# A change to a kernel

A Trainium2 kernel in Tile for eight cores. Each change is traced through the code before it is run; then its result is given, and at the end why.

## The kernel

This version passes the check below. Parts that the changes do not touch are left out, as marked.

~~~python
import math
import ml_dtypes
import numpy as np
import concourse.bass as bass
import concourse.tile as tile
from concourse import mybir
from concourse.libnrt import ArmIdentity
from concourse.kernels.custom_comms.operand import get_peer_info
F32 = mybir.dt.float32
F16 = mybir.dt.float16
I32 = mybir.dt.int32
BF = mybir.dt.bfloat16
AF = mybir.ActivationFunctionType
OP = mybir.AluOpType
ENG = mybir.EngineType
GROUPS = [list(range(8))]
D = 128
HID = 192
NT = 4
# ... lines 20 to 41 stand in the diff
    t[:, 128:256] = np.triu(np.ones((128, 128)), 1)
    t[:, 256:288] = np.tile(np.arange(8) - 16, 4)[None, :]
    return t.astype(ml_dtypes.bfloat16)
def _consts_16():
    return np.eye(128, dtype=np.float16)
def _consts_f():
    t = np.zeros((128, 296), np.float32)
    t[:, 0:8] = np.arange(8)[None, :] * 128 + np.arange(128)[:, None] - 2048
    t[:, 8:40] = np.tile(np.arange(8, 0, -1), 4)[None, :]
    t[:, 40:168] = np.eye(128)
    t[:, 168:296] = np.eye(128) - 1.0 / 128
    return t
def kernel(tc, ins, outs):
    nc = tc.nc
    x_in = ins["L0_attn_x"]
    Wi, conv_w, conv_b = ins["L0_attn_Wi"], ins["L0_attn_conv_w"], ins["L0_attn_conv_b"]
    Wg, bg, fb, Wo = ins["L0_attn_Wg"], ins["L0_attn_bg"], ins["L0_attn_forget_base"], ins["L0_attn_Wo"]
    cent, ln_g, ln_b = ins["L0_ffn_centroids"], ins["L0_ffn_ln_g"], ins["L0_ffn_ln_b"]
    w1, b1, w2, b2 = ins["L0_ffn_w1"], ins["L0_ffn_b1"], ins["L0_ffn_w2"], ins["L0_ffn_b2"]
    c_in, wmod_in = ins["L0_c"], ins["L0_wmod"]
    out = outs[0]
    core_d = nc.inline_tensor(_core_table(), name="core_c")
    cb_d = nc.inline_tensor(_consts_b(), name="consts_b")
    c16_d = nc.inline_tensor(_consts_16(), name="consts_16")
    iota_d = nc.inline_tensor((np.arange(1024) - 2048).astype(np.float16).reshape(1, 1024), name="iota_c")
    cf_d = nc.inline_tensor(_consts_f(), name="consts_f")
    sb_cm = tc.sbuf_pool(name="sb", bufs=1)
    ps_cm = tc.psum_pool(name="ps", bufs=1)
    with sb_cm as sb, ps_cm as ps, tc.manual_schedule(engines={ENG.PE, ENG.DVE, ENG.Activation, ENG.Pool}):
        V, A, T, G = nc.vector, nc.scalar, nc.tensor, nc.gpsimd
        def S(shape, dt, name):
# ... lines 73 to 86 stand in the diff
        wi = S([128, 4, D], BF, "wi")
        cwb = S([128, HID, 4], BF, "cwb")
        wmod = S([128, 6 * D], BF, "wmod")
        wg = S([128, 3, HID], BF, "wg")
        wo = S([128, HID], BF, "wo")
        cstb = S([128, 288], BF, "cstb")
        id16 = S([128, 128], F16, "id16")
        iota = S([128, 1024], F16, "iota")
        cstf = S([128, 296], F32, "cstf")
        cg = S([24, D], BF, "cg")
        b1r = S([8, FF], BF, "b1r")
        b2r = S([8, D], BF, "b2r")
        w1_sb = S([128, E, FF], BF, "w1_sb")
        w2_sb = S([128, E, 4, D], BF, "w2_sb")
        epsc = S([128, 1], F32, "epsc")
        pre0 = S([128, 1], F32, "pre0")
        with nc.allow_non_contiguous_dma(reason="small parameter columns"):
# ... lines 104 to 126 stand in the diff
            nc.sync.dma_start(out=cg[16:24], in_=ln_b[:, :])
            nc.sync.dma_start(out=w1_sb[:], in_=w1[:, :, :].rearrange("e d f -> d e f"))
            nc.sync.dma_start(out=wo[:], in_=Wo[:, :])
            nc.sync.dma_start(out=id16[:], in_=c16_d[:, :])
            nc.sync.dma_start(out=b1r[:], in_=b1[:, :])
            nc.sync.dma_start(out=b2r[:], in_=b2[:, :])
            nc.sync.dma_start(out=w2_sb[:], in_=w2[:, :, :].rearrange("e (f c) d -> f e c d", c=4))
            nc.sync.dma_start(out=iota[:], in_=iota_d[:, :].broadcast_to((128, 1024)))
        identb = cstb[:, 0:128]
        utri = cstb[:, 128:256]
        ebase = cstb[:, 256:288]
        ident = cstf[:, 40:168]
        cmat = cstf[:, 168:296]
        zb = S([128, 512], BF, "zb")
        V.memset(zb[:], 0.0)
        one6 = S([128, 1], F32, "one6")
# ... lines 143 to 168 stand in the diff
                if src is None:
                    T.matmul(dmy[:], zb[:, 0:128], zb[:], start=True, stop=True)
                else:
                    T.matmul(dmy[:], z16[:], src, start=True, stop=True)
# ... lines 173 to 236 stand in the diff
        colp = P([128, 16], F32, "colp", "z", 1)
# ... lines 238 to 306 stand in the diff
        T.matmul(fP[1][:], wgT_m[:, 256:384], u_m[:], start=True, stop=False)
# ... lines 308 to 325 stand in the diff
            n = S(shape, F32, nm + "_n")
            G.tensor_scalar(p[:], src, 0.25, -0.25, op0=OP.max, op1=OP.add)
            G.tensor_scalar(n[:], src, -0.25, None, op0=OP.min)
            G.tensor_scalar(dst, src, 0.0, 0.5, op0=OP.is_ge, op1=OP.mult)
            G.tensor_tensor(p[:], p[:], n[:], OP.add)
            G.tensor_tensor(dst, dst, p[:], OP.add)
        gah = S([128, 1], F32, "gah")
        clampsign(gah[:], modc[:, 2:3], [128, 1], "ga")
        G.tensor_scalar(gah[:], gah[:], 0.5, None, op0=OP.mult)
        wos16 = S([128, 256], F16, "wos16")
        G.tensor_scalar(wos16[:, 0:HID], wo[:], gah[:], None, op0=OP.mult)
        G.tensor_copy(wos16[:, HID:256], wos16[:, 128:HID])
        wop = P([128, 256], F16, "wop", "t", 2)
        T.transpose(wop[:, 0:128], wos16[:, 0:128], id16[:])
        T.transpose(wop[:, 128:256], wos16[:, 128:256], id16[:])
        warm(6, u_m[:])
        sst = S([128, 6], F32, "sst")
        smv = S([128, 2], F32, "smv")
        V.bn_stats(out=sst[:], in_=sb_bc)
        V.bn_aggr(out=smv[:], in_=sst[:])
        vse = S([128, 1], F32, "vse")
        V.tensor_scalar(vse[:], smv[:, 1:2], EPS, None, op0=OP.add)
        rm = S([128, 138], F32, "rm")
        rw = S([128, 10], F32, "rw")
        wcol = S([128, 1], F32, "wcol")
        G.tensor_scalar(wcol[:], modc[:, 4:5], 1.0, None, op0=OP.add)
        G.tensor_scalar(rw[:, 0:8], cgT[:, 0:8], wcol[:], None, op0=OP.mult)
        G.tensor_scalar(rw[:, 8:9], modc[:, 3:4], smv[:, 0:1], wcol[:], op0=OP.subtract, op1=OP.mult)
        G.tensor_scalar(rw[:, 8:9], rw[:, 8:9], 2.0 / D, None, op0=OP.mult)
        G.tensor_scalar(rw[:, 9:10], wcol[:], 1.0 / D, None, op0=OP.mult)
        G.tensor_scalar(rm[:, 0:128], rows[:, 1, :], 1.0, None, op0=OP.add)
        G.tensor_tensor(rm[:, 0:128], rm[:, 0:128], cmat, OP.mult)
        rmp = P([128, 18], F32, "rmp", "t", 2)
        T.matmul(rmp[:, 0:10], cmat, rw[:], start=True, stop=True)
# ... lines 360 to 386 stand in the diff
        b1x = P([128, 4, 8], F32, "b1x", "t", 2)
        for c in range(4):
            T.matmul(b1x[:, c, :], b1r[:, c::4], identb[0:8, 0:8], start=True, stop=False)
            for e in range(E):
                T.matmul(b1x[:, c, e:e + 1], w1_sb[:, e, c::4], lnbT[:, e:e + 1], start=False, stop=(e == E - 1))
        xt_m = S([128, 512], F16, "xt_m")
        xt_t = S([64, 512], F16, "xt_t")
        warm(9, T2[:])
        V.tensor_tensor(xt_m[:], iu_m[:], be_m[:], OP.mult)
        V.tensor_tensor_scan(hl_m, al_m[:], xt_m[:], 0.0, OP.mult, OP.add)
        V.tensor_tensor(xt_t[:], iu_t[:], be_t[:], OP.mult)
        V.tensor_tensor_scan(hA_t[0:64, :], al_t[:], xt_t[:], 0.0, OP.mult, OP.add)
        g_m = S([128, 512], F16, "g_m")
        g_t = S([128, 512], F16, "g_t")
        A.activation(g_m[:], gP_m[:], AF.Gelu)
        A.activation(g_t[:], gP_t[:], AF.Gelu)
        A.copy(rm[:, 128:138], rmps[:, 0:10])
        A.activation(pre0[:], epsc[:], AF.Sqrt)
# ... lines 405 to 412 stand in the diff
        payr = S([4, 128], F32, "payr")
        V.tensor_scalar(payr[:], payp[:], core[0:4, 1:2], None, op0=OP.mult)
        rec = S([32, 128], F32, "rec")
        with tc.collective(replica_groups=GROUPS, shared_outs=[rec[:]], sems=1, stream="carry") as cc:
# ... lines 417 to 436 stand in the diff
        def perm(t):
            return t[:].rearrange("c (p i) -> c i p", i=NT)
        zP = [P([128, 2, D], F32, "zP0", "z", 1), P([128, 2, D], F32, "zP1", "m", 4)]
        for j in range(2):
            T.matmul(zP[j][:], identb, x_sb[:, 2 * j:2 * j + 2, :], start=True, stop=False)
            for q in range(2):
                T.matmul(zP[j][:, q, :], tk(gh_m, 2 * j + q), woT[:, 0:128], start=False, stop=False)
# ... lines 444 to 462 stand in the diff
        T.matmul(zT[:], woh[:], perm(gA_m), start=False, stop=False)
        T.matmul(zT[:], woT[:, 128:256], perm(ght), start=False, stop=True)
        for j in range(2):
            for q in range(2):
                T.matmul(zP[j][:, q, :], tk(gA_m, 2 * j + q), woh[:], start=False, stop=False)
            for q in range(2):
                T.matmul(zP[j][:, q, :], tk(ght, 2 * j + q), woT[:, 128:256], start=False, stop=(q == 1))
        zTs = S([128, NT, 128], F32, "zTs")
        A.copy(zTs[:, 0:2, :], zT[:, 0:2, :])
        V.tensor_copy(zTs[:, 2:4, :], zT[:, 2:4, :])
        def z(i):
            return zP[i // 2][:, i % 2, :]
        x1 = S([128, NT, D], F32, "x1")
        st2 = S([128, NT, 6], F32, "st2")
        mv2 = S([128, NT, 2], F32, "mv2")
        sd2 = S([128, NT], F32, "sd2")
        r2 = S([128, NT], F32, "r2")
        aP = [P([128, 2, 138], F32, "aP%d" % j, "m", 4) for j in range(2)]
        for i in range(NT):
            T.matmul(aP[i // 2][:, i % 2, :], zTs[:, i, :], rm[:], start=True, stop=True)
        for i in range(NT):
            V.bn_stats(out=st2[:, i, :], in_=z(i))
            if i:
                V.bn_aggr(out=mv2[:, i - 1, :], in_=st2[:, i - 1, :])
            if i % 2:
                A.copy(x1[:, i - 1:i + 1, :], zP[i // 2][:])
        cm = S([128, NT, 10], F32, "cm")
        V.tensor_copy(cm[:, 0:2, :], aP[0][:, :, 128:138])
        V.bn_aggr(out=mv2[:, 3, :], in_=st2[:, 3, :])
# ... lines 492 to 516 stand in the diff
        T.matmul(slp[:, 0:32], onesb[:], ebase, start=True, stop=False)
        T.matmul(slp[:, 0:32], utri, ohf, start=False, stop=False)
        T.matmul(slp[:, 8:32], onesb[:], ohf[:, 0:24], start=False, stop=False)
        T.matmul(slp[:, 16:32], onesb[:], ohf[:, 0:16], start=False, stop=False)
# ... lines 521 to 549 stand in the diff
        res = S([128, NT, D], F32, "res")
        alp = S([128, NT], F32, "alp")
        ea = S([128, NT], F32, "ea")
        cnt = S([128, 1], I32, "cnt")
        xs = S([128, 1024], BF, "xs")
        xsP = [P([128, 512], F32, "xsP", "t", 2) for h in range(2)]
        srP = P([128, 512], F32, "srP", "z", 1)
# ... lines 557 to 562 stand in the diff
        for h in range(2):
# ... lines 564 to 596 stand in the diff
                ysP[k] = P([128, 2, D], F32, "ysP", "t", 2)
            T.matmul(ysP[k][:, e % 2, :], identb[:, e:e + 1].broadcast_to((128, 128)), b2x[:], start=True, stop=False)
            for c in range(4):
                T.matmul(ysP[k][:, e % 2, :], hcs[e][:, c, :], w2_sb[:, e, c, :], start=False, stop=(c == 3))
            if e % 2:
                (A.copy if k in (0, 3) else V.tensor_copy)(ys[:, 2 * k:2 * k + 2, :], ysP[k][:])
        def pt(e):
            V.tensor_scalar(pts[e][:], sr[:], cstf[:, e:e + 1], None, op0=OP.is_equal)
        oP = [P([128, 2, D], F32, "oP0", "z", 1), P([128, 2, D], F32, "oP1", "y", 1)]
        def back(i, es, last):
            for e in es:
                T.matmul(oP[i // 2][:, i % 2, :], pts[e][:, i * 128:(i + 1) * 128], ys[:, e, :], start=False,
                         stop=(last and e == es[-1] and i % 2 == 1))
        up(0)
        A.copy(sr[:], srP[:])
        for e in (7, 6):
            G.tensor_scalar(pts[e][:], sr[:], cstf[:, e:e + 1], None, op0=OP.is_equal)
        G.tensor_tensor(gh2[:], h2[:], gb_bc[:].unsqueeze(1).broadcast_to((128, NT, D)), OP.mult)
        G.tensor_tensor(res[:], gh2[:], x1[:], OP.add)
        up(1)
        pt(0)
        up(2)
        pt(1)
        down(0)
        up(3)
        pt(2)
        down(1)
        up(4)
        pt(3)
        down(2)
        up(5)
        pt(4)
        pt(5)
        down(3)
        up(6)
        for j in range(2):
            T.matmul(oP[j][:].rearrange("p i d -> p (i d)"), zb[:, 0:128], zb[:, 0:256], start=True, stop=False)
        down(4)
        up(7)
        for i in range(NT):
            back(i, (0, 1, 2, 3), False)
        down(5)
        A.activation(ea[:], mx[:], AF.Tanh, scale=0.5)
        V.tensor_scalar(alp[:], ea[:], 0.5, 0.5, op0=OP.mult, op1=OP.add)
        down(6)
        down(7)
        for i in range(NT):
            back(i, (4, 5), False)
        for i in range(NT):
            back(i, (6, 7), True)
        cmax = nc.values_load(cnt[0:1, 0:1], min_val=0, max_val=512)
        with tc.If(cmax > 128):
            x3p = P([128, NT, 128], BF, "x3p", "t", 2)
            for i in range(NT):
                tr(x3p[:, i, :], xn3[:, i, :], 128)
            x3T = S([128, NT * 128], BF, "x3T")
            nc.vector.tensor_copy(x3T[:], x3p[:].rearrange("d i p -> d (i p)"))
            ohd = S([128, NT, E], F32, "ohd")
            V.tensor_tensor(ohd[:], ohb[:], cstf[:, 8:40].rearrange("p (i e) -> p i e", i=NT), OP.mult)
            m2 = S([128, NT], F32, "m2")
            V.tensor_reduce(out=m2[:], in_=ohd[:], axis=mybir.AxisListType.X, op=OP.max)
            ohb32 = S([128, NT, E], F32, "ohb32")
            V.tensor_tensor(ohb32[:], ohd[:], m2[:].unsqueeze(2).broadcast_to((128, NT, E)), OP.is_equal)
            acc = S([128, NT, D], F32, "acc")
            nc.vector.memset(acc[:], 0.0)
            for e in range(E):
                hcs = []
                for c in range(4):
                    hp = P([128, 512], F32, "hpd", "m", 4)
                    nc.tensor.matmul(hp[:], w1s[:, e, c::4], x3T[:], start=True, stop=True)
                    hc = sb.tile([128, 512], BF, name="hcd", bufs=4)
                    nc.vector.tensor_scalar(hc[:], hp[:], b1s[:, c, e:e + 1], 0.0, op0=OP.add, op1=OP.max)
                    hcs.append(hc)
                op_ = P([128, NT, D], F32, "op_", "t", 2)
                for i in range(NT):
                    for c in range(4):
                        nc.tensor.matmul(op_[:, i, :], hcs[c][:, i * 128:(i + 1) * 128], w2_sb[:, e, c, :],
                                         start=(c == 0), stop=False)
                    nc.tensor.matmul(op_[:, i, :], identb[:, e:e + 1].broadcast_to((128, 128)), b2g[:], start=False, stop=True)
                for i in range(NT):
                    nc.vector.scalar_tensor_tensor(acc[:, i, :], op_[:, i, :], ohb32[:, i, e:e + 1], acc[:, i, :],
                                                   op0=OP.mult, op1=OP.add)
            for j in range(2):
                V.tensor_copy(oP[j][:], acc[:, 2 * j:2 * j + 2, :])
        fins = [S([128, 2, D], BF, "fin%d" % i) for i in range(2)]
        for i in range(NT):
            V.scalar_tensor_tensor(fins[i // 2][:, i % 2, :], oP[i // 2][:, i % 2, :], alp[:, i:i + 1], res[:, i, :], op0=OP.mult, op1=OP.add)
# ... lines 684 to 687 left out
        with tc.collective(replica_groups=GROUPS, shared_outs=[a[:] for a in allo], sems=2, stream="gather") as cc:
            recvs = cc.sems
            for arm in tc.SwitchCoreId([ENG.Pool], n=128):
                r = arm.logical % 8
                base = arm.logical - r
                if r == 0:
                    cc.wait_entry_barrier(synchronizes=[a[:] for a in allo])
# ... lines 695 to 697 left out
                    for i in range(2):
                        cc.wait_inc(recvs[i], total, acquire=[allo[i][:]])
                else:
                    pi = get_peer_info(arm.pa, place[base])
                    for i in range(2):
                        cc.remote_dma(allo[i][:, r - 1, :], fins[i][:].rearrange("p i d -> p (i d)"), remote_sem=recvs[i], pid=pi.peer_pid,
# ... lines 704 to 707 left out
        for j in range(2):
            nc.sync.dma_start(out=ov[:, 1:8, 2 * j:2 * j + 2, :], in_=allo[j][:].rearrange("p r (i d) -> p r i d", d=D))
~~~

## The check

Each version is built for the chip and then run in the instruction-level simulator with its race detector on. The run must end, and the outputs must be finite and agree with the reference within bounds. A version can fail by a data race, a semaphore race, a deadlock, NaN or inf, wrong values, a read of memory that it has not written, or a refusal by the build. The simulator fills memory that was never written with NaN and refuses most reads of bytes that still belong to an earlier tile. Tile gives a tile its slot at its first write; tiles of one tag take their slots in the order in which the code first writes them, while other ready work may be reordered; a deadlock over slots is found when the kernel is built. The race detector takes semaphore waits and drains, with what follows from them, as order. Queue order serves between TensorE's matmuls and transposes, except in the row-tile case below; on another engine it does not order a compute instruction's write after an earlier compute instruction's read, whatever the distance. It also counts as data races, when nothing orders them, two engines on one PSUM bank and 32-partition quadrant, reads included; two matmuls from different row tiles of one tiling mode into one bank and quadrant; and two Pool instructions in which different Q7 cores both read or both write the same 16 partitions, the cores being counted from each operand's start partition. A wait on an engine's compute instruction covers its earlier compute instructions. Most reads of SBUF or PSUM bytes last written under another tensor's name are refused, padding included.

## Change 1, to the kernel above

~~~diff
--- before.py
+++ after.py
@@ -20,22 +20,24 @@
 E = 8
 FF = 512
 EPS = 1e-5
-WARM0 = 8
-WARM1 = 5
+WARM0 = 5
+WARM1 = 2
 WARM2 = 6
 def input_shard_spec():
     return {
-        "L0_attn_x": ("core_a", None, None),
+        "L0_attn_x": ("core_a", ("core_b", "hbm"), None),
         "L0_c": ("core_a", None),
     }
 def _core_table():
-    t = np.zeros((8, 16), np.float32)
+    t = np.zeros((8, 128, 20), np.float32)
     for r in range(8):
-        t[r, 0] = 0.0 if r % 4 == 0 else 1.0
-        t[r, 1] = 0.0 if r % 4 == 3 else 1.0
+        t[r, :, 0] = 0.0 if r % 4 == 0 else 1.0
+        t[r, :, 1] = 0.0 if r % 4 == 3 else 1.0
         if r > 0:
-            t[r, 2 + r - 1] = 1.0
-    return t
+            t[r, :, 2 + r - 1] = 1.0
+            for j in range(3):
+                t[r, 3 * (r - 1) + j, 16 + j] = 1.0
+    return t.reshape(1024, 20)
 def _consts_b():
     t = np.zeros((128, 288), np.float32)
     t[:, 0:128] = np.eye(128)
@@ -73,14 +75,12 @@
             return sb.tile(shape, dt, name=name)
         def P(shape, dt, name, tag, bufs):
             return ps.tile(shape, dt, name=name, tag=tag, bufs=bufs)
-        pid_s = nc.sync.partition_id()
-        off = (pid_s % 4) * 512
         xf = x_in[:, :, :].flatten_outer_dims()
         DV = (1, 3, 5, 7)
         x_sb = S([128, NT, D], BF, "x_sb")
-        xh = S([3, D], BF, "xh")
-        hoff = ((pid_s + 3) % 4) * 512 + 509
-        core = S([128, 16], F32, "core")
+        xhs = S([3, D], BF, "xhs")
+        xh = S([24, D], BF, "xh")
+        core = S([128, 20], F32, "core")
         c_col = S([128, 1], BF, "c_col")
         rf = S([3, 64], BF, "rf")
         rb = S([9, 64], BF, "rb")
@@ -104,23 +104,29 @@
             wiv = Wi[:, :].rearrange("(g r) d -> r g d", r=HID)
             wgv = Wg[:, :].rearrange("(g r) d -> r g d", r=HID)
             V.memset(epsc[:], EPS)
-            A.activation(pre0[:], epsc[:], AF.Softplus)
-            A.dma_start(out=rf[:], in_=fb[:].rearrange("(a b) -> a b", b=64))
+            A.activation(pre0[:], epsc[:], AF.Tanh)
+            nc.sync.dma_start(out=x_sb[:], in_=xf[:, :].rearrange("(p i) d -> p i d", i=NT))
+            A.dma_start(out=c_col[:], in_=c_in[0, :].unsqueeze(1))
+            nc.sync.dma_start(out=xhs[:], in_=xf[509:512, :])
             A.dma_start(out=wi[:, 0:4:2, :], in_=wiv[0:128])
             A.dma_start(out=wi[0:64, 1:4:2, :], in_=wiv[128:192])
-            nc.sync.dma_start(out=x_sb[:], in_=xf[bass.ds(off, 512), :].rearrange("(p i) d -> p i d", i=NT))
-            nc.sync.dma_start(out=xh[:], in_=xf[bass.ds(hoff, 3), :])
-            nc.sync.dma_start(out=core[:], in_=core_d[bass.ds(pid_s, 1), :].broadcast_to((128, 16)))
             G.dma_start(out=cstb[:], in_=cb_d[:, :])
-            G.dma_start(out=c_col[:], in_=c_in[0, :].unsqueeze(1))
+            G.dma_start(out=wmod[:, 0:384], in_=wmod_in[:, 0:384])
             G.dma_start(out=wi[64:128, 1:4:2, :], in_=wiv[128:192])
-            G.dma_start(out=wmod[:], in_=wmod_in[:, :])
             G.dma_start(out=cwb[:].rearrange("p h k -> p (h k)"), in_=conv_w[:, :, :].rearrange("h o k -> o (h k)").broadcast_to((128, HID * 4)))
+            with tc.collective(replica_groups=GROUPS, shared_outs=[xh[:]], sems=1, stream="halo") as cc:
+                (recv,) = cc.sems
+                inc = cc.remote_dma_broadcast_einops(xh[:], xhs[:], remote_sem=recv, repeat="R p f -> S (R p) f")
+                cc.wait_inc(recv, inc, acquire=[xh[:]])
             G.dma_start(out=wg[:, 0:2, :], in_=wgv[0:128])
             G.dma_start(out=wg[0:64, 2, :], in_=wgv[128:192, 0])
             G.dma_start(out=wg[64:128, 2, :], in_=wgv[128:192, 1])
             nc.sync.dma_start(out=rb[0:3], in_=conv_b[:].rearrange("(a b) -> a b", b=64))
             nc.sync.dma_start(out=rb[3:9], in_=bg[:].rearrange("(a b) -> a b", b=64))
+            nc.sync.dma_start(out=wmod[:, 384:768], in_=wmod_in[:, 384:768])
+            pid_s = nc.sync.partition_id()
+            nc.sync.dma_start(out=core[:], in_=core_d[bass.ds(pid_s * 128, 128), :])
+            nc.sync.dma_start(out=rf[:], in_=fb[:].rearrange("(a b) -> a b", b=64))
             nc.sync.dma_start(out=cstf[:], in_=cf_d[:, :])
             nc.sync.dma_start(out=cg[0:8], in_=cent[:, :])
             nc.sync.dma_start(out=cg[8:16], in_=ln_g[:, :])
@@ -143,26 +149,18 @@
         V.memset(one6[:], 1.0 + 1e-6)
         st = S([128, NT + 1, 6], F32, "st")
         mv = S([128, NT + 1, 2], F32, "mv")
-        V.memset(mv[:, NT, :], 1.0)
         pay = S([128, 4], F32, "pay")
         V.memset(pay[:], 0.0)
         onesb = S([128, 128], BF, "onesb")
-        V.memset(onesb[:], 1.0)
         wgT_t = S([128, 384], F16, "wgT_t")
         V.memset(wgT_t[:], 0.0)
-        b2g = S([128, D], BF, "b2g")
-        V.memset(b2g[:], 0.0)
-        b2x = S([128, D], BF, "b2x")
-        V.memset(b2x[:], 0.0)
-        bz = S([128, 4, 4, 8], BF, "bz")
-        V.memset(bz[:], 0.0)
         z16 = S([128, 128], F16, "z16")
         V.memset(z16[:], 0.0)
-        lb = S([128, 128], BF, "lb")
-        V.memset(lb[:], 0.0)
+        b2g = S([128, D], BF, "b2g")
+        b2x = S([128, D], BF, "b2x")
+        bz = S([128, 4, 4, 8], BF, "bz")
         allo = [S([128, 7, 2 * D], BF, "allo%d" % i) for i in range(2)]
-        for a in allo:
-            V.memset(a[:], 0.0)
+        V.memset(allo[0][:], 0.0)
         dmy = P([128, 512], F32, "dmy", "y", 1)
         def warm(n, src=None):
             for _ in range(n):
@@ -173,64 +171,52 @@
         def tr(dst, src, k):
             T.transpose(dst, src, identb[0:k, 0:k])
         warm(WARM0)
-        ra = S([3, 2, 64], F32, "ra")
-        A.activation(ra[:], rf[:].unsqueeze(1).broadcast_to((3, 2, 64)), AF.Softplus)
-        A.activation(pre0[:], epsc[:], AF.Tanh)
         th = S([128, 1], F32, "th")
         A.activation(th[:], c_col[:], AF.Tanh, scale=0.5)
         A.activation(pre0[:], epsc[:], AF.Sqrt)
         sg = S([128, 1], F32, "sg")
         sc = S([128, 1], F32, "sc")
         shl = S([128, 2], BF, "shl")
-        small = [lambda: V.tensor_scalar(sg[:], th[:], 0.5, 0.5, op0=OP.mult, op1=OP.add),
-                 lambda: V.tensor_tensor(sc[:], sg[:], c_col[:], OP.mult),
-                 lambda: V.tensor_copy(shl[:, 0:1], sc[:]),
-                 lambda: V.tensor_tensor(shl[:, 1:2], sc[:], shl[:, 0:1], OP.subtract)]
-        for i in range(NT):
-            V.bn_stats(out=st[:, i, :], in_=x_sb[:, i, :])
-        V.bn_stats(out=st[0:3, NT, :], in_=xh[:])
-        small[0]()
+        V.bn_stats(out=st[:, 0, :], in_=x_sb[:, 0, :])
+        V.bn_stats(out=st[:, 1, :], in_=x_sb[:, 1, :])
+        V.tensor_scalar(sg[:], th[:], 0.5, 0.5, op0=OP.mult, op1=OP.add)
+        V.bn_stats(out=st[:, 2, :], in_=x_sb[:, 2, :])
+        V.tensor_tensor(sc[:], sg[:], c_col[:], OP.mult)
+        V.bn_stats(out=st[:, 3, :], in_=x_sb[:, 3, :])
         V.bn_aggr(out=mv[:, 0, :], in_=st[:, 0, :])
+        V.tensor_copy(shl[:, 0:1], sc[:])
         V.bn_aggr(out=mv[:, 1, :], in_=st[:, 1, :])
-        small[1]()
         V.bn_aggr(out=mv[:, 2, :], in_=st[:, 2, :])
         V.bn_aggr(out=mv[:, 3, :], in_=st[:, 3, :])
-        small[2]()
-        V.bn_aggr(out=mv[0:3, NT, :], in_=st[0:3, NT, :])
-        r2b = S([9, 2, 64], F32, "r2b")
-        small[3]()
-        V.tensor_copy(r2b[:], rb[:].unsqueeze(1).broadcast_to((9, 2, 64)))
+        V.tensor_tensor(shl[:, 1:2], sc[:], shl[:, 0:1], OP.subtract)
+        V.memset(onesb[:], 1.0)
         wiP = P([128, 4, 128], BF, "wiP", "t", 2)
-        for a in range(4):
+        for a in (2, 3, 0, 1):
             tr(wiP[:, a, :], wi[:, a, :], 128)
-        warm(WARM1)
         sd1 = S([128, NT + 1], F32, "sd1")
-        A.activation(sd1[:], mv[:, :, 1], AF.Sqrt, bias=epsc[:])
+        A.activation(sd1[:, 0:NT], mv[:, 0:NT, 1], AF.Sqrt, bias=epsc[:])
         wiT = S([128, 4 * 128], F16, "wiT")
         A.copy(wiT[:], wiP[:].rearrange("p a b -> p (a b)"))
         modp = P([128, 6, 2], F32, "modp", "t", 2)
-        for j in range(6):
+        for j in range(3):
             T.matmul(modp[:, j, :], wmod[:, j * D:(j + 1) * D], shl[:], start=True, stop=True)
-        sh_bc = S([128, 2, 128], BF, "sh_bc")
-        G.tensor_scalar(sh_bc[:, 0, :], onesb[:], shl[:, 0:1], None, op0=OP.mult)
-        G.tensor_scalar(sh_bc[:, 1, :], onesb[:], shl[:, 1:2], None, op0=OP.mult)
+        warm(WARM1)
         uTm = S([128, 4, 128], F16, "uTm")
         uTt = S([128, 4, 128], F16, "uTt")
         def tap_m(eng, k):
             eng.tensor_tensor(uTm[:, k, :], wiT[:, 256:384], cwb[:, 0:128, k], OP.mult)
-        for k in (2, 3):
-            tap_m(G, k)
-        for k in range(4):
+        tap_m(G, 0)
+        for k in (3, 2, 1, 0):
             G.tensor_tensor(uTt[:, k, :].rearrange("p (a b) -> p a b", a=2), wiT[:, 384:512].rearrange("p (a b) -> p a b", a=2),
                             cwb[:, 128:192, k].unsqueeze(1).broadcast_to((128, 2, 64)), OP.mult)
         modc = S([128, 6], F32, "modc")
-        V.tensor_reduce(out=modc[:], in_=modp[:], axis=mybir.AxisListType.X, op=OP.add)
         r1 = S([128, NT + 1], F32, "r1")
-        V.reciprocal(r1[:], sd1[:])
+        V.tensor_reduce(out=modc[:, 0:3], in_=modp[:, 0:3], axis=mybir.AxisListType.X, op=OP.add)
+        V.reciprocal(r1[:, 0:NT], sd1[:, 0:NT])
         ca1 = S([128, 1], F32, "ca1")
         V.tensor_scalar(ca1[:], modc[:, 1:2], 1.0, None, op0=OP.add)
         xn = S([128, NT, D], BF, "xn")
-        xnh = S([3, D], BF, "xnh")
+        xnh = S([24, D], F32, "xnh")
         hT = S([128, 3 + 512], F16, "hT")
         xq = [P([128, 256], BF, "xp%d" % j, "m", 4) for j in range(2)]
         xp = [q[:].rearrange("p (a b) -> p a b", b=128) for q in xq]
@@ -238,69 +224,71 @@
         xph = colp[:, 12:15]
         gp = P([128, 384], BF, "gp", "t", 2)
         gp2 = P([64, 384], BF, "gp2", "t", 2)
-        def wgtr(a):
+        for i in range(NT):
+            V.tensor_scalar(xn[:, i, :], x_sb[:, i, :], mv[:, i, 0:1], r1[:, i:i + 1], op0=OP.subtract, op1=OP.mult)
+            tr(xq[i // 2][:, (i % 2) * 128:(i % 2) * 128 + 128], xn[:, i, :], 128)
+        hTv = hT[:, 3:515].rearrange("d (p i) -> d i p", i=NT)
+        A.activation(hTv[:, 0:2, :], xp[0], AF.Identity, scale=ca1[:], bias=modc[:, 0:1])
+        tap_m(V, 3)
+        tap_m(V, 2)
+        V.tensor_scalar(hTv[:, 2:4, :], xp[1], ca1[:], modc[:, 0:1], op0=OP.mult, op1=OP.add)
+        tap_m(V, 1)
+        V.bn_stats(out=st[0:24, NT, :], in_=xh[:])
+        r2b = S([9, 2, 64], F32, "r2b")
+        V.tensor_copy(r2b[:], rb[:].unsqueeze(1).broadcast_to((9, 2, 64)))
+        V.bn_aggr(out=mv[0:24, NT, :], in_=st[0:24, NT, :])
+        A.activation(sd1[0:24, NT:NT + 1], mv[0:24, NT, 1:2], AF.Sqrt, bias=epsc[0:24])
+        ra = S([3, 2, 64], F32, "ra")
+        A.activation(ra[:], rf[:].unsqueeze(1).broadcast_to((3, 2, 64)), AF.Softplus)
+        hth = S([128, 3], F32, "hth")
+        uP_m = P([128, 512], F32, "uP_m", "m", 4)
+        uP_t = P([128, 512], F32, "uP_t", "m", 4)
+        gP_m = P([128, 512], F32, "gP_m", "m", 4)
+        gP_t = P([128, 512], F32, "gP_t", "m", 4)
+        def conv(up_, w):
+            for k in (3, 2, 1, 0):
+                T.matmul(up_[:, 3 - k:512], w[:, k, :], hT[:, 3:3 + 512 - (3 - k)], start=(k == 3), stop=False)
+        def conv_halo(up_, w):
+            for k in (2, 1, 0):
+                T.matmul(up_[:, 0:3 - k], w[:, k, :], hT[:, k:3], start=False, stop=(k == 0))
+        conv(uP_m, uTm)
+        for a in range(3):
             tr(gp[:, a * 128:(a + 1) * 128], wg[:, a, 0:128], 128)
             tr(gp2[:, a * 128:(a + 1) * 128], wg[:, a, 128:192], 128)
-        wgtr(0)
-        wgtr(1)
-        for i in range(NT):
-            V.tensor_scalar(xn[:, i, :], x_sb[:, i, :], mv[:, i, 0:1], r1[:, i:i + 1], op0=OP.subtract, op1=OP.mult)
-            tr(xq[i // 2][:, (i % 2) * 128:(i % 2) * 128 + 128], xn[:, i, :], 128)
-            if i == 1:
-                V.tensor_scalar(xnh[:], xh[:], mv[0:3, NT, 0:1], r1[0:3, NT:NT + 1], op0=OP.subtract, op1=OP.mult)
-                T.matmul(xph, xnh[:], identb[0:3, 0:3], start=True, stop=True)
-        wgtr(2)
+        V.reciprocal(r1[0:24, NT:NT + 1], sd1[0:24, NT:NT + 1])
+        V.tensor_scalar(xnh[:], xh[:], mv[0:24, NT, 0:1], r1[0:24, NT:NT + 1], op0=OP.subtract, op1=OP.mult)
+        T.matmul(xph, xnh[:], core[0:24, 16:19], start=True, stop=True)
         T.transpose(colp[:, 3:12], r2b[:].rearrange("a b c -> a (b c)"), ident[0:9, 0:9])
-        T.transpose(colp[:, 0:3], ra[:].rearrange("a b c -> a (b c)"), ident[0:3, 0:3])
-        hTv = hT[:, 3:515].rearrange("d (p i) -> d i p", i=NT)
-        A.activation(hTv[:, 0:2, :], xp[0], AF.Identity, scale=ca1[:], bias=modc[:, 0:1])
-        hth = S([128, 3], F32, "hth")
-        tap_m(V, 0)
+        conv(uP_t, uTt)
         V.tensor_scalar(hth[:], xph, ca1[:], modc[:, 0:1], op0=OP.mult, op1=OP.add)
-        V.tensor_scalar(hTv[:, 2:4, :], xp[1], ca1[:], modc[:, 0:1], op0=OP.mult, op1=OP.add)
         V.tensor_scalar(hT[:, 0:3], hth[:], core[:, 0:1], None, op0=OP.mult)
-        tap_m(V, 1)
-        uP_m = P([128, 512], F32, "uP_m", "m", 4)
-        uP_t = P([128, 512], F32, "uP_t", "m", 4)
-        for k in range(4):
-            T.matmul(uP_m[:], uTm[:, k, :], hT[:, k:k + 512], start=(k == 0), stop=(k == 3))
+        conv_halo(uP_m, uTm)
+        conv_halo(uP_t, uTt)
         wgT_m = S([128, 384], F16, "wgT_m")
-        A.copy(wgT_m[:], gp[:])
-        A.copy(wgT_t[0:64], gp2[:])
-        A.activation(pre0[:], epsc[:], AF.Tanh)
-        for k in range(4):
-            T.matmul(uP_t[:], uTt[:, k, :], hT[:, k:k + 512], start=(k == 0), stop=(k == 3))
         colv = S([128, 8], F32, "colv")
         cp3 = colp[:, 0:12].rearrange("p (a b) -> p a b", b=3)
         cv2 = colv[:].rearrange("p (a b) -> p a b", b=2)
-        V.tensor_copy(cv2[0:64, :, :], cp3[0:64, :, 0:3:2])
-        V.tensor_copy(cv2[64:128, :, :], cp3[64:128, :, 1:3])
+        V.tensor_copy(cv2[0:64, 1:4, :], cp3[0:64, 1:4, 0:3:2])
+        V.tensor_copy(cv2[64:128, 1:4, :], cp3[64:128, 1:4, 1:3])
         V.tensor_copy(colv[64:128, 5:6], colp[64:128, 11:12])
-        gP_m = P([128, 512], F32, "gP_m", "m", 4)
-        gP_t = P([128, 512], F32, "gP_t", "m", 4)
+        V.tensor_copy(wgT_m[:], gp[:])
+        A.copy(wgT_t[0:64], gp2[:])
+        A.activation(pre0[:], epsc[:], AF.Tanh)
+        T.transpose(colp[:, 0:3], ra[:].rearrange("a b c -> a (b c)"), ident[0:3, 0:3])
         u_m = S([128, 512], F16, "u_m")
         u_t = S([128, 512], F16, "u_t")
         V.tensor_scalar(u_m[:], uP_m[:], colv[:, 2:3], None, op0=OP.add)
         V.tensor_scalar(u_t[:], uP_t[:], colv[:, 3:4], None, op0=OP.add)
+        V.tensor_copy(cv2[0:64, 0:1, :], cp3[0:64, 0:1, 0:3:2])
+        V.tensor_copy(cv2[64:128, 0:1, :], cp3[64:128, 0:1, 1:3])
         hb = S([128, 3], F32, "hb")
         V.tensor_scalar(hb[:], colv[:, 4:7], 0.5, None, op0=OP.mult)
         m4 = S([128, 2], F32, "m4")
         V.tensor_scalar(m4[:], colv[:, 0:2], -4.0, None, op0=OP.mult)
+        m5 = S([128, 2], F32, "m5")
+        V.tensor_scalar(m5[:], colv[:, 0:2], -2048.0, None, op0=OP.mult)
         T.matmul(gP_m[:], wiT[:, 0:128], hT[:, 3:515], start=True, stop=True)
         T.matmul(gP_t[:], wiT[:, 128:256], hT[:, 3:515], start=True, stop=True)
-        rowp = P([128, 3, D], F32, "rowp", "t", 2)
-        for k in range(2):
-            T.matmul(rowp[:].rearrange("p a d -> p (a d)"), sh_bc[:, k, :], wmod[:, 3 * D:6 * D],
-                     start=(k == 0), stop=(k == 1))
-        rows = S([128, 3, D], F32, "rows")
-        A.copy(rows[:], rowp[:])
-        sb_bc = rows[:, 0, :]
-        cgp = P([128, 24], BF, "cgp", "t", 2)
-        tr(cgp[:], cg[:], 24)
-        cgT = S([128, 24], F32, "cgT")
-        A.copy(cgT[:], cgp[:])
-        lnbT = S([128, 8], BF, "lnbT")
-        G.tensor_copy(lnbT[:], cgT[:, 16:24])
         fP = [P([128, 512], F32, "fP0", "m", 4), P([128, 512], F32, "fP1", "m", 4), P([128, 512], F32, "fP2", "z", 1)]
         T.matmul(fP[0][:], wgT_m[:, 0:128], u_m[:], start=True, stop=False)
         T.matmul(fP[0][:], wgT_t[:, 0:128], u_t[:], start=False, stop=True)
@@ -308,18 +296,37 @@
         T.matmul(fP[1][:], wgT_t[:, 256:384], u_t[:], start=False, stop=True)
         T.matmul(fP[2][:], wgT_m[:, 128:256], u_m[:], start=True, stop=False)
         T.matmul(fP[2][:], wgT_t[:, 128:256], u_t[:], start=False, stop=True)
+        modq = P([128, 3, 2], F32, "modq", "y", 1)
+        for j in range(3, 6):
+            T.matmul(modq[:, j - 3, :], wmod[:, j * D:(j + 1) * D], shl[:], start=True, stop=True)
+        rowp = P([128, 3, D], F32, "rowp", "t", 2)
+        for k in range(2):
+            T.matmul(rowp[:].rearrange("p a d -> p (a d)"), shl[:, k:k + 1].broadcast_to((128, 128)), wmod[:, 3 * D:6 * D],
+                     start=(k == 0), stop=(k == 1))
+        rows = S([128, 3, D], F32, "rows")
+        sb_bc = rows[:, 0, :]
+        cgp = P([128, 24], BF, "cgp", "t", 2)
+        tr(cgp[:], cg[:], 24)
+        cgT = S([128, 24], F32, "cgT")
+        V.tensor_copy(cgT[:], cgp[:])
+        V.tensor_copy(rows[:], rowp[:])
+        V.tensor_reduce(out=modc[:, 3:6], in_=modq[:], axis=mybir.AxisListType.X, op=OP.add)
+        lnbT = S([128, 8], BF, "lnbT")
+        G.tensor_copy(lnbT[:], cgT[:, 16:24])
         T0 = S([128, 512], F32, "T0")
         T1 = S([128, 512], F32, "T1")
         T2 = S([128, 512], F16, "T2")
         al_m = S([128, 512], F32, "al_m")
         al_t = S([64, 512], F32, "al_t")
-        A.activation(T0[:], fP[0][:], AF.Tanh, scale=0.5, bias=hb[:, 0:1])
+        sT = S([128, 2], F32, "sT")
+        A.activation(T0[:], fP[0][:], AF.Tanh, scale=0.5, bias=hb[:, 0:1], accum_out=sT[:, 0:1])
         A.activation(al_m[:], T0[:], AF.Exp, scale=m4[:, 0:1], bias=m4[:, 0:1])
-        A.activation(T1[:], fP[1][:], AF.Tanh, scale=0.5, bias=hb[:, 1:2])
+        A.activation(T1[:], fP[1][:], AF.Tanh, scale=0.5, bias=hb[:, 1:2], accum_out=sT[:, 1:2])
         A.activation(al_t[:], T1[0:64, :], AF.Exp, scale=m4[0:64, 1:2], bias=m4[0:64, 1:2])
         a2_m = S([128, 512], F32, "a2_m")
         a2_t = S([64, 512], F32, "a2_t")
-        A.activation(a2_t[:], al_t[:], AF.Square)
+        A.activation(pay[:, 0:1], sT[:, 0:1], AF.Exp, scale=m4[:, 0:1], bias=m5[:, 0:1])
+        A.activation(pay[64:128, 2:3], sT[0:64, 1:2], AF.Exp, scale=m4[0:64, 1:2], bias=m5[0:64, 1:2])
         A.activation(T2[:], fP[2][:], AF.Tanh, scale=0.5, bias=hb[:, 2:3])
         def clampsign(dst, src, shape, nm):
             p = S(shape, F32, nm + "_p")
@@ -360,27 +367,34 @@
         T.matmul(rmp[:, 10:18], modc[:, 3:4].broadcast_to((128, 128)), cgT[:, 0:8], start=True, stop=True)
         gb_bc = S([128, D], F32, "gb_bc")
         clampsign(gb_bc[:], rows[:, 2, :], [128, D], "gb")
+        G.memset(b2g[:], 0.0)
+        G.memset(b2x[:], 0.0)
+        G.memset(bz[:], 0.0)
         G.tensor_tensor(b2g[0:8], b2r[:], gb_bc[0:8], OP.mult)
+        for e in range(E):
+            G.tensor_tensor(w2_sb[:, e], w2_sb[:, e], gb_bc[:].unsqueeze(1).broadcast_to((128, 4, D)), OP.mult)
+        G.memset(allo[1][:], 0.0)
         w1s = S([128, E, FF], BF, "w1s")
         def scale_w1(es):
             for e in es:
                 V.tensor_scalar(w1s[:, e, :], w1_sb[:, e, :], cgT[:, 8 + e:9 + e], None, op0=OP.mult)
-        scale_w1(range(0, 4))
+        scale_w1(range(0, 2))
         Ah_m = S([128, 2, 512], F16, "Ah_m")
         Ac_m, hl_m = Ah_m[:, 0, :], Ah_m[:, 1, :]
         hA_t = S([128, 512], F16, "hA_t")
         V.tensor_tensor(a2_m[:], al_m[:], al_m[:], OP.mult)
+        scale_w1(range(2, 4))
+        iu_m = S([128, 512], F16, "iu_m")
+        iu_t = S([64, 512], F16, "iu_t")
+        V.scalar_tensor_tensor(iu_t[:], T1[64:128, :], 1.0, u_t[64:128, :], op0=OP.add, op1=OP.mult)
+        V.tensor_tensor(a2_t[:], al_t[:], al_t[:], OP.mult)
         woT = S([128, 256], F16, "woT")
         V.tensor_tensor_scan(Ac_m, al_m[:], zb[:], 1.0, OP.mult, OP.add)
-        V.tensor_tensor_scan(hA_t[64:128, :], al_t[:], zb[0:64, :], 1.0, OP.mult, OP.add)
         rmps = S([128, 18], F32, "rmps")
         be_m = S([128, 512], F16, "be_m")
         be_t = S([64, 512], F16, "be_t")
         A.activation(be_m[:], a2_m[:], AF.Sqrt, scale=-1.0, bias=one6[:])
         A.activation(be_t[:], a2_t[:], AF.Sqrt, scale=-1.0, bias=one6[0:64])
-        iu_m = S([128, 512], F16, "iu_m")
-        iu_t = S([64, 512], F16, "iu_t")
-        V.scalar_tensor_tensor(iu_t[:], T1[64:128, :], 1.0, u_t[64:128, :], op0=OP.add, op1=OP.mult)
         V.scalar_tensor_tensor(iu_m[:], T2[:], 1.0, u_m[:], op0=OP.add, op1=OP.mult)
         V.tensor_copy(rmps[:], rmp[:])
         V.tensor_copy(woT[:], wop[:])
@@ -405,8 +419,7 @@
         b1s = S([128, 4, 8], F32, "b1s")
         b1sb = S([128, E, 4], BF, "b1sb")
         nb1 = S([128, E, 4], F32, "nb1")
-        V.tensor_copy(pay[:, 0:2], Ah_m[:, :, 511])
-        V.tensor_copy(pay[64:128, 2:3], hA_t[64:128, 511:512])
+        V.tensor_copy(pay[:, 1:2], hl_m[:, 511:512])
         V.tensor_copy(pay[64:128, 3:4], hA_t[0:64, 511:512])
         payp = P([4, 128], F32, "payp", "t", 2)
         T.transpose(payp[:], pay[:], ident)
@@ -417,20 +430,20 @@
             (recv,) = cc.sems
             inc = cc.remote_dma_broadcast_einops(rec[:], payr[:], remote_sem=recv, repeat="R p f -> S (R p) f")
             cc.wait_inc(recv, inc, acquire=[rec[:]])
-        for e in range(E):
-            G.tensor_tensor(w2_sb[:, e], w2_sb[:, e], gb_bc[:].unsqueeze(1).broadcast_to((128, 4, D)), OP.mult)
         gh_m = S([128, 512], F16, "gh_m")
         gA_m = S([128, 512], F16, "gA_m")
         ght = S([128, 512], F16, "ght")
         V.tensor_tensor(gh_m[:], g_m[:], hl_m, OP.mult)
+        V.tensor_tensor_scan(hA_t[64:128, :], al_t[:], zb[0:64, :], 1.0, OP.mult, OP.add)
         V.tensor_tensor(gA_m[:], g_m[:], Ac_m, OP.mult)
         V.tensor_tensor(ght[:], g_t[:], hA_t[:], OP.mult)
-        scale_w1(range(4, 8))
         V.tensor_copy(b1s[:], b1x[:])
         V.tensor_copy(b1sb[:].rearrange("p e c -> p c e"), b1s[:])
         V.tensor_scalar(nb1[:], b1sb[:], -1.0, None, op0=OP.mult)
         for k, e in enumerate(DV):
             V.tensor_copy(bz[:, k, :, e], b1sb[:, e, :])
+        for e in range(4, 8):
+            A.activation(w1s[:, e, :], w1_sb[:, e, :], AF.Copy, scale=cgT[:, 8 + e:9 + e])
         def tk(t, i):
             return t[:].rearrange("c (p i) -> c p i", i=NT)[:, :, i]
         zT = P([128, NT, 128], F32, "zT", "m", 4)
@@ -444,19 +457,17 @@
         T.matmul(zT[:], woT[:, 0:128], perm(gh_m), start=True, stop=False)
         for i in range(NT):
             T.matmul(zT[:, i, :], x_sb[:, i, :], identb, start=False, stop=False)
-        lbp = P([32, 128], BF, "lbp", "t", 2)
-        tr(lbp[:], b1sb[:].rearrange("p e c -> p (e c)"), 128)
-        A.copy(lb[0:32], lbp[:])
         recp = P([128, 32], F32, "recp", "t", 2)
         T.transpose(recp[:], rec[:], ident[0:32, 0:32])
         pre = S([128, 2, 8], F32, "pre")
-        recT = S([128, 2, 2, 8], F32, "recT")
-        V.tensor_copy(recT[:], recp[:].rearrange("p (r j k) -> p k j r", j=2, k=2))
-        V.tensor_tensor_scan(pre[:].rearrange("p a b -> p (a b)"), recT[:, 0].rearrange("p a b -> p (a b)"),
-                             recT[:, 1].rearrange("p a b -> p (a b)"), 0.0, OP.mult, OP.add)
-        V.tensor_tensor(pre[:], pre[:], core[:, 2:10].unsqueeze(1).broadcast_to((128, 2, 8)), OP.mult)
+        recT = S([128, 2, 8], F32, "recT")
+        V.tensor_copy(recT[:], recp[:].rearrange("p (r j k) -> p k j r", j=2, k=2)[:, 1])
+        for j in range(2):
+            V.tensor_tensor_scan(pre[:, j], recp[:, 2 * j:32:4], recT[:, j], 0.0, OP.mult, OP.add)
         hin = S([128, 2], F32, "hin")
-        V.tensor_reduce(out=hin[:], in_=pre[:], axis=mybir.AxisListType.X, op=OP.add)
+        hj = S([128, 2, 8], F32, "hj")
+        for j in range(2):
+            V.scalar_tensor_tensor(hj[:, j], pre[:, j], 1.0, core[:, 2:10], op0=OP.mult, op1=OP.mult, accum_out=hin[:, j:j + 1])
         woh = S([128, D], F16, "woh")
         A.activation(woT[64:128, 128:256], woT[64:128, 128:256], AF.Copy, scale=hin[64:128, 1:2])
         V.tensor_scalar(woh[:], woT[:, 0:128], hin[:, 0:1], None, op0=OP.mult)
@@ -492,25 +503,37 @@
         A.activation(sd2[:], mv2[:, :, 1], AF.Sqrt, bias=epsc[:])
         ea2 = S([128, NT], F32, "ea2")
         sqj = S([128, 128], F32, "sqj")
-        for i in range(NT):
+        for i in range(2):
             A.activation(sqj[:], aP[i // 2][:, i % 2, 0:D], AF.Square, scale=float(D) ** -0.5, accum_out=ea2[:, i:i + 1])
+        V.reciprocal(r2[:], sd2[:])
         V.tensor_copy(cm[:, 2:4, :], aP[1][:, :, 128:138])
-        V.reciprocal(r2[:], sd2[:])
+        for i in range(2, 4):
+            A.activation(sqj[:], aP[i // 2][:, i % 2, 0:D], AF.Square, scale=float(D) ** -0.5, accum_out=ea2[:, i:i + 1])
         ma2 = S([128, NT], F32, "ma2")
+        aff = S([128, NT, E], F32, "aff")
+        mu3 = S([128, NT], F32, "mu3")
+        mx = S([128, NT], F32, "mx")
+        h2 = S([128, NT, D], F32, "h2")
+        ohb = S([128, NT, E], BF, "ohb")
+        xn3 = S([128, NT, D], BF, "xn3")
+        r3 = S([128, NT], F32, "r3")
+        t3 = S([128, NT], F32, "t3")
+        slm = S([128, NT, E], F32, "slm")
+        slot = S([128, NT], F32, "slot")
+        sd3 = S([128, NT], F32, "sd3")
+        nmr = S([128, NT], F32, "nmr")
+        cnts = S([128, E], F32, "cnts")
+        slot16 = S([128, NT], F16, "slot16")
+        def mod2(i):
+            V.scalar_tensor_tensor(h2[:, i, :], aP[i // 2][:, i % 2, 0:D], r2[:, i:i + 1], sb_bc, op0=OP.mult, op1=OP.add)
+        V.tensor_tensor(aff[:], cm[:, :, 0:8], r2[:].unsqueeze(2).broadcast_to((128, NT, E)), OP.mult)
         V.tensor_tensor(ma2[:], cm[:, :, 9], cm[:, :, 9], OP.mult)
-        aff = S([128, NT, E], F32, "aff")
-        V.tensor_tensor(aff[:], cm[:, :, 0:8], r2[:].unsqueeze(2).broadcast_to((128, NT, E)), OP.mult)
-        mu3 = S([128, NT], F32, "mu3")
         V.tensor_tensor(mu3[:], cm[:, :, 9], r2[:], OP.mult)
         V.tensor_tensor(aff[:], aff[:], rmps[:, 10:18].unsqueeze(1).broadcast_to((128, NT, E)), OP.add)
         V.tensor_scalar(mu3[:], mu3[:], smv[:, 0:1], None, op0=OP.add)
-        mx = S([128, NT], F32, "mx")
+        V.tensor_tensor(t3[:], ea2[:], ma2[:], OP.subtract)
         V.tensor_reduce(out=mx[:], in_=aff[:], axis=mybir.AxisListType.X, op=OP.max)
-        h2 = S([128, NT, D], F32, "h2")
-        def mod2(i):
-            V.scalar_tensor_tensor(h2[:, i, :], aP[i // 2][:, i % 2, 0:D], r2[:, i:i + 1], sb_bc, op0=OP.mult, op1=OP.add)
-        mod2(0)
-        ohb = S([128, NT, E], BF, "ohb")
+        V.tensor_tensor(t3[:], t3[:], r2[:], OP.mult)
         V.tensor_tensor(ohb[:], aff[:], mx[:].unsqueeze(2).broadcast_to((128, NT, E)), OP.is_ge)
         ohf = ohb[:].rearrange("p i e -> p (i e)")
         slp = P([128, 40], F32, "slp", "y", 1)
@@ -521,29 +544,17 @@
         T.matmul(slp[:, 24:32], onesb[:], ohf[:, 0:8], start=False, stop=True)
         for i in range(NT):
             T.matmul(slp[:, 32:40], onesb[:], ohb[:, i, :], start=(i == 0), stop=(i == NT - 1))
-        xn3 = S([128, NT, D], BF, "xn3")
-        r3 = S([128, NT], F32, "r3")
-        t3 = S([128, NT], F32, "t3")
-        V.tensor_tensor(t3[:], ea2[:], ma2[:], OP.subtract)
+        V.tensor_tensor(t3[:], t3[:], cm[:, :, 8], OP.add)
+        mod2(0)
+        V.tensor_tensor(t3[:], t3[:], r2[:], OP.mult)
+        A.activation(sd3[:], t3[:], AF.Sqrt, bias=vse[:])
         mod2(1)
-        V.tensor_tensor(t3[:], t3[:], r2[:], OP.mult)
-        slm = S([128, NT, E], F32, "slm")
         V.tensor_tensor(slm[:], slp[:, 0:32].rearrange("p (i e) -> p i e", i=NT), ohb[:], OP.mult)
-        V.tensor_tensor(t3[:], t3[:], cm[:, :, 8], OP.add)
-        slot = S([128, NT], F32, "slot")
+        V.reciprocal(r3[:], sd3[:])
         V.tensor_reduce(out=slot[:], in_=slm[:], axis=mybir.AxisListType.X, op=OP.min)
-        V.tensor_tensor(t3[:], t3[:], r2[:], OP.mult)
-        sd3 = S([128, NT], F32, "sd3")
-        A.activation(sd3[:], t3[:], AF.Sqrt, bias=vse[:])
-        mod2(2)
-        mod2(3)
-        V.reciprocal(r3[:], sd3[:])
-        nmr = S([128, NT], F32, "nmr")
-        cnts = S([128, E], F32, "cnts")
-        slot16 = S([128, NT], F16, "slot16")
         V.tensor_copy(cnts[:], slp[:, 32:40])
+        V.scalar_tensor_tensor(nmr[:], mu3[:], -1.0, r3[:], op0=OP.mult, op1=OP.mult)
         V.tensor_copy(slot16[:], slot[:])
-        V.scalar_tensor_tensor(nmr[:], mu3[:], -1.0, r3[:], op0=OP.mult, op1=OP.mult)
         for i in range(NT):
             A.activation(xn3[:, i, :], h2[:, i, :], AF.Identity, scale=r3[:, i:i + 1], bias=nmr[:, i:i + 1])
         gh2 = S([128, NT, D], F32, "gh2")
@@ -557,6 +568,10 @@
         dmy2 = P([128, 512], F32, "dmy2", "m", 4)
         for _ in range(WARM2):
             T.matmul(dmy2[:], zb[:, 0:128], zb[:], start=True, stop=True)
+        bxp = P([8, D], F32, "bxp", "y", 1)
+        for k, e in enumerate(DV):
+            for c in range(4):
+                T.matmul(bxp[:], bz[:, k, c, :], w2_sb[:, e, c, :], start=(k == 0 and c == 0), stop=(k == 3 and c == 3))
         for i in range(NT):
             T.matmul(srP[:, i * 128:(i + 1) * 128], slot16[:, i:i + 1].broadcast_to((128, 128)), id16[:],
                      start=True, stop=True)
@@ -564,33 +579,28 @@
             for i in range(NT):
                 pm = sb.tile([128, 512], BF, name="pm", bufs=8)
                 (G if h == 1 and i == NT - 1 else V).tensor_scalar(pm[:], iota[:, h * 512:(h + 1) * 512], slot[:, i:i + 1], None, op0=OP.is_equal)
+                if h == 0 and i < 2:
+                    mod2(2 + i)
                 T.matmul(xsP[h][:], xn3[:, i, :], pm[:], start=(i == 0), stop=(i == NT - 1))
-            A.copy(xs[:, h * 512:(h + 1) * 512], xsP[h][:])
-        bxp = P([8, D], F32, "bxp", "y", 1)
-        for k, e in enumerate(DV):
-            for c in range(4):
-                T.matmul(bxp[:], bz[:, k, c, :], w2_sb[:, e, c, :], start=(k == 0 and c == 0), stop=(k == 3 and c == 3))
+            if h == 0:
+                A.copy(xs[:, 0:512], xsP[0][:])
         V.tensor_tensor(b2x[0:8], bxp[:], b2g[0:8], OP.add)
         V.tensor_reduce(out=cnt[:], in_=cnts[:], axis=mybir.AxisListType.X, op=OP.max)
+        V.tensor_copy(xs[:, 512:1024], xsP[1][:])
         sr = S([128, 512], F16, "sr")
         pts = [S([128, 512], BF, "pt%d" % e) for e in range(E)]
         ys = S([128, E, D], BF, "ys")
         hps, hcs, ysP = {}, {}, {}
         def up(e):
             hps[e] = P([128, 4, 128], F32, "hp", "m", 4)
-            if e not in DV:
-                T.matmul(hps[e][:], lb[:], identb[:, 4 * e:4 * e + 4].unsqueeze(2).broadcast_to((128, 4, 128)),
-                         start=True, stop=False)
             for c in range(4):
-                if e in DV:
-                    T.matmul(hps[e][:, c, :], w1s[:, e, c::4], xs[:, e * 128:(e + 1) * 128], start=True, stop=True)
-                else:
-                    T.matmul(hps[e][:, c, :], w1s[:, e, c::4], xs[:, e * 128:(e + 1) * 128], start=False, stop=(c == 3))
+                T.matmul(hps[e][:, c, :], w1s[:, e, c::4], xs[:, e * 128:(e + 1) * 128], start=True, stop=True)
             hcs[e] = sb.tile([128, 4, 128], BF, name="hc", bufs=8)
             if e in DV:
                 V.tensor_tensor(hcs[e][:], hps[e][:], nb1[:, e, :].unsqueeze(2).broadcast_to((128, 4, 128)), OP.max)
             else:
-                A.activation(hcs[e][:], hps[e][:], AF.Relu)
+                for c in range(4):
+                    A.activation(hcs[e][:, c, :], hps[e][:, c, :], AF.Relu, bias=b1s[:, c, e:e + 1])
         def down(e):
             k = e // 2
             if e % 2 == 0:
~~~

### Trace

1. Hunks in order.
 - Constants: WARM0 and WARM1 shrink; x is sharded by `core_b`; the core table becomes 1024 by 20.
 - Tiles: `xhs` [3,D], `xh` [24,D], `core` [128,20].
 - Loads: static x loads; a "halo" collective with one semaphore; `wmod` in two halves.
 - Memsets: the `onesb` memset moves later; `b2g`, `b2x`, `bz` and `allo[1]` move to Pool; `lb` goes.
 - Front end: `modp` matmuls for j 0..2 only; `sh_bc` is gone; tap order changes.
 - Convolution: split into `conv` and `conv_halo`; `xnh` is F32 with a selection matmul; `colv` column group 0 is filled later.
 - Gates: new `modq` in PSUM tag "y", bufs 1; `rowp` and `cgp` move after `fP`; `sT` sums feed `pay`.
 - Carry: `recT` is [128,2,8], with two scans and `hj` with accumulated `hin`.
 - Router and FFN: `mod2` and `t3` reordered; `bxp` earlier; bias goes into Relu; `lbp` is removed.

2. Halo content. Row `3*(r-1)+j` of column `16+j` is 1. For r=1 that is rows 0..2, for r=4 rows 9..11, for r=7 rows 18..20, all below 24. `repeat="R p f -> S (R p) f"` puts rank R's three rows at 3R. `xf[509:512]` is the sender's last three rows of 512. For r=0 the columns are zero, and for r=4 column 0 zeroes the result. `cc.wait_inc(recv, inc, acquire=[xh[:]])` precedes `V.bn_stats(out=st[0:24, NT, :], in_=xh[:])`, so the halo values close.

3. Are the unwritten statistics rows read? `mv[:, NT, :]` has lost its memset. The new reads are `st[0:24, NT, :]`, `mv[0:24, NT, 0:1]`, `mv[0:24, NT, 1:2]`, `sd1[0:24, NT:NT + 1]` and `r1[0:24, NT:NT + 1]`, each written on 0:24 first. The other calls take `0:NT`. No unwritten byte is read.

4. Conv index check. The old sum was out[j] += w_k·hT[k+j].
 - k=3: `up_[:, 0:512]` from `hT[:, 3:515]`, start.
 - k=2: `up_[:, 1:512]` from `hT[:, 3:514]`; j=1 reads 3.
 - k=0: `up_[:, 3:512]` from `hT[:, 3:512]`; j=3 reads 3.
 - Halo, k=2: column 0 from hT[2]. k=0: columns 0..2 from hT[0..2].
 Every pair appears once. Per the PSUM page of the Trainium skill, only a start matmul clears a bank's bits. `uP_m` fills its own 2 KiB bank, so transposes and `conv(uP_t)` in between leave its bits alone. It closes.

5. Tag "m", four slots, by first writes: xp0, xp1, uP_m, uP_t, gP_m, gP_t, fP0, fP1. gP_m needs xp0 freed by the `hTv` activation, already issued. fP0 needs uP_m freed by `V.tensor_scalar(u_m[:], ...)`, which does not depend on later PE work. The early `P(...)` calls for gP do not matter, since the slot is taken at first write. Tag "z": colp, then fP2, after the last `cv2` copies, which need the `ra` transpose issued earlier on PE. It closes.

6. Tag "t", two slots: wiP, modp, gp, gp2, rowp, cgp, wop, rmp. rowp waits for gp's reader `V.tensor_copy(wgT_m[:], gp[:])` or gp2's `A.copy`, both needed before fP anyway. cgp, wop and rmp wait for copies on V whose sources are already issued. Removing `lbp` takes out one tile and its A copy. It closes.

7. Tag "y", one slot. The tiles are `dmy`, `modq`, `slp`, `bxp`, `oP1`. `dmy = P([128, 512], F32, "dmy", "y", 1)` is created once, and `warm` always writes that same object.
 PE program order after the change:
 - `warm(WARM0)`: 5 matmuls into dmy, which takes the slot.
 - `warm(WARM1)`: 2 more.
 - fP matmuls, then `T.matmul(modq[:, j - 3, :], ...)` for j=3,4,5, the first write of modq.
 - later `warm(6, u_m[:])`, after the `wop` transposes.
 - later `warm(9, T2[:])`, after the b1x loop.
 Question: can modq get the slot while dmy still has 15 writes to come?

8. A tile's release depends on all its accessors, so dmy's release stands behind the last of `warm(9, T2[:])`. The single "y" buffer has no second place for modq. modq's first matmul therefore waits for the release, while those warm matmuls follow it on PE. `tc.manual_schedule(engines={ENG.PE, ...})` lists PE, so PE keeps the written order. The cycle is modq j=3 → release of dmy → `warm(9)` → modq j=3.

9. Could a new dmy arise before `warm(6, ...)`? The name is never reassigned in the printed lines or the diff; `dmy2` is a separate tile on "m". Could the warm matmuls move ahead? Their data would permit it, since T2 comes from fP2 and not from modq, but the fixed PE order does not. Before the change, the next "y" tile was `slp`, first written well after `warm(9, T2[:])`, so no cycle existed then. The finding stands: a slot deadlock.

10. Carry. A is the product of exp(m4·(T+1)) over 512 columns, so exp(m4·ΣT + 512·m4). 512·(-4) is -2048, which matches `m5`. `recp[:, 2 * j:32:4]` takes eight ranks at r·4+2j, the k=0 entries; `recT` takes k=1. Each scan starts from 0 for its j, as the old joint scan did in effect, since rank 0 of j=1 must not carry over: that product is wiped only if A is tiny, or its effect was negligible. The new form is the stricter one. `pay[0:64, 2:4]` stays zero from the memset. Each scan has one PSUM input and one SBUF input, within the VectorE limit of one tensor input from PSUM.

11. Remaining places.
 - `b2g`, `b2x` and `bz` are memset on Pool before their later writers, which Tile orders as overlapping writes.
 - `onesb` is still set before `slp`; its former reader `sh_bc` is gone.
 - The Relu bias `b1s[:, c, e:e + 1]` is [128,1] and replaces the `lb` matmul with the same term; the activation takes a per-partition pointer.
 - `xs[:, 512:1024]` is now written by V, before `up(4)` reads it.
 - `mod2(2)` and `mod2(3)` run before the `xn3` matmuls that need them in V order; PE's wait on xn3 blocks no V work they need.
 No further fault is found there.

12. Weighing. The numeric rewrites agree with the old ones. The "y" slot is asked for by modq between two uses of dmy on the same in-order engine, which closes a cycle on every schedule. Builds find such a cycle before any run, so it is met first. The forecast is a slot deadlock around `modq`. What remains open is only whether the scheduler might let the later warm matmuls pass ahead.

Verdict before the run: it deadlocks (chance of passing: 6 in 100).

### Result

The version deadlocked.

~~~text
concourse.bass_interp.DeadlockException: Deadlock detected!
Tile modq_325 (needed by I-326, InstMatmult from kernel.py::301) is waiting for a slot of tag 'y' of pool 'ps' (bufs=1); all of that tag's slots are held by dmy_181.
If the tiles on a line above must be live at the same time, raise bufs= for their tag or give some of them another tag.
Core 0, ins I-327, InstMatmult from kernel.py::301 deadlocked waiting for instruction I-326, InstMatmult from kernel.py::301 to start in instruction I-327
Core 0, ins I-328, InstMatmult from kernel.py::301 deadlocked waiting for instruction I-327, InstMatmult from kernel.py::301 to start in instruction I-328
Core 0, ins I-330, InstMatmult from kernel.py::304 deadlocked waiting for instruction I-328, InstMatmult from kernel.py::301 to start in instruction I-330
Core 0, ins I-331, InstMatmult from kernel.py::304 deadlocked waiting for instruction I-330, InstMatmult from kernel.py::304 to start in instruction I-331
Core 0, ins I-334, InstMatmult from kernel.py::172 deadlocked waiting for instruction I-331, InstMatmult from kernel.py::304 to start in instruction I-334
Core 0, ins I-334, InstMatmult from kernel.py::172 deadlocked waiting for instruction I-330, InstMatmult from kernel.py::304 to start in instruction I-334
Core 0, ins I-336, InstTensorCopy from kernel.py::311 deadlocked waiting for instruction I-334, InstMatmult from kernel.py::172 to complete in instruction I-336
Core 0, ins I-336, InstTensorCopy from kernel.py::311 deadlocked waiting for instruction I-330, InstMatmult from kernel.py::304 to start in instruction I-336
Core 0, ins I-337, InstTensorCopy from kernel.py::312 deadlocked waiting for instruction I-331, InstMatmult from concourse/kernel
~~~

## Trying a fix

Trace steps 7 and 8 found it: modq_325's first matmul I-326 (line 301) needs tag 'y', held by dmy_181 until `warm(9, T2[:])`, later on PE. The later warm matmuls need their own tile, so that dmy retires after `warm(WARM1)`; all eight banks are spoken for.

~~~diff
--- before.py
+++ after.py
@@ -346,4 +346,5 @@
         T.transpose(wop[:, 0:128], wos16[:, 0:128], id16[:])
         T.transpose(wop[:, 128:256], wos16[:, 128:256], id16[:])
+        dmy = P([128, 512], F32, "dmyw", "y", 1)
         warm(6, u_m[:])
         sst = S([128, 6], F32, "sst")
~~~

`warm` looks `dmy` up when called, so `warm(6)` and `warm(9)` write dmyw. Tag 'y' then runs dmy, modq, dmyw, slp, bxp, oP1. dmyw waits only for the reduce of modq on V, whose sources PE has already issued. The bank count stays eight. The remaining risk is a fault that the build error hid, in the halo, the split convolution or the carry numerics. Chance of passing: 80 in 100.

The patched version read memory that it had not written, or went out of bounds.

~~~text
concourse.bass_interp.WorkerFailure: Worker process crashed during simulation: 1 (exit code 1), 2 (exit code 1), 3 (exit code 1), 4 (exit code 1), 5 (exit code 1), 6 (exit code 1), 7 (exit code 1), 8 (exit code 1)
Worker 1 raised RuntimeError: Attempt to read data for sbuf tensor h2_608 (id: 129) accessed memory that's uninitialized
(The other workers' errors are in this exception's `raised`, and on stderr.)
~~~

### A second try, on top of the first

The first try's fault is gone: the build gets past modq, and a second one that it hid now shows. Worker 1 reads h2_608 uninitialized. The change moved `mod2(2)` and `mod2(3)` into the `pm` loop at h == 0, but `A.activation(xn3[:, i, :], h2[:, i, :], ...)` still runs over all four i above that loop. For i = 2 and 3 no write of `h2[:, i, :]` precedes the read in the code, so there is nothing for it to wait on. Trace step 11 compared `mod2` only with the `xn3` matmuls. A repair has to put each `xn3` activation after its `mod2`. Moving activations 2 and 3 into the loop keeps the late `mod2` that the change wanted. Among the printed lines the reordered tiles `t3`, `ea2`, `hA_t`, `colv` and `modc` are all written before they are read.

~~~diff
--- before.py
+++ after.py
@@ -557,5 +557,5 @@
         V.scalar_tensor_tensor(nmr[:], mu3[:], -1.0, r3[:], op0=OP.mult, op1=OP.mult)
         V.tensor_copy(slot16[:], slot[:])
-        for i in range(NT):
+        for i in range(2):
             A.activation(xn3[:, i, :], h2[:, i, :], AF.Identity, scale=r3[:, i:i + 1], bias=nmr[:, i:i + 1])
         gh2 = S([128, NT, D], F32, "gh2")
@@ -583,4 +583,5 @@
                 if h == 0 and i < 2:
                     mod2(2 + i)
+                    A.activation(xn3[:, 2 + i, :], h2[:, 2 + i, :], AF.Identity, scale=r3[:, 2 + i:3 + i], bias=nmr[:, 2 + i:3 + i])
                 T.matmul(xsP[h][:], xn3[:, i, :], pm[:], start=(i == 0), stop=(i == NT - 1))
             if h == 0:
~~~

At h == 0, i = 0 and 1 now write `h2` slices 2 and 3 and then `xn3` slices 2 and 3, ahead of the matmuls at i = 2 and 3. `r3` and `nmr` are ready before the loop, and `aP1` is freed by V before `hp` needs its slot. No tile or bank is added. What remains is a fault in values or a race later in the run, since only the part up to `h2` has been exercised. Chance of passing: 82 in 100.

The patched version passed the check.

The pass confirms both cures: `modq` gets its slot, and each `xn3` activation follows its `mod2`. The patched version was not run on a chip. "need their own tile" is too strong: `modq` could also take tag "t" if its reduce ran before the `cgT` copy. Given up is an overlap: `warm(6, u_m[:])` now waits for the reduce of `modq`. Nothing of the change is undone.

## Why change 1 failed

The first rule comes from the code and the message: with `bufs` 1, a tile gets its slot only after the last access to the tile holding it, and the manual schedule keeps the tensor queue as written. Before the change, the next "y" tile was first written after both later warm calls.

The second rule is from the dependency tracking: in straight code, of the writes to a tile, a read waits only for those that stand before it in the code. Before the change, all four `mod2` calls stood before the `xn3` activations.

On a chip. The build stops while the instructions are being ordered, so no program exists and nothing reaches a chip.

The trace in hindsight. Steps 7 and 8 decided it. The first run settles the doubt left in step 12: the later warm matmuls did not pass ahead.

Step 11 checks the wrong reader. "`mod2(2)` and `mod2(3)` run before the `xn3` matmuls that need them" holds for the written order of the matmuls, but what reads `h2` there is the `xn3` activations. So "No further fault is found there" closed too early: the first try's run met that fault once the build got past the slot.

Step 10 is false in "that product is wiped only if A is tiny, or its effect was negligible". Column 1 of the core table is 0 for `r % 4 == 3`, and `payr` is multiplied by it. Rank 7 therefore sends zeros, and the old scan's state was exactly 0 when j=1 began. The two forms agree, so "The new form is the stricter one" is false too.

Step 4 is too narrow in "only a start matmul clears a bank's bits": by the PSUM page of the Trainium skill, a transpose of 2-byte elements clears its bank's bits as well. Its conclusion holds, because the transposes in between write other banks.

Step 6 is false where it has `cgp` wait for copies on V alone. `rowp` and `cgp` take the two slots that `gp` and `gp2` leave, and `gp2` is freed by `A.copy(wgT_t[0:64], gp2[:])`. Its conclusion holds, because the source of that copy is issued earlier on PE as well.

To carry over. When a new tile joins a one-buffer tag under a manual schedule, find the last access to the tile already holding the slot, helper calls included, and check that it does not have to wait for the new tile's first write, as it does when it comes later on the same engine or depends on what follows that write. When a producer is moved later, check the operation that reads it directly, not only the consumers further on.
